# A change to a kernel

A Trainium2 kernel in raw Bass. Each change is traced through the code before it is run; then its result is given, and at the end why.

## The inputs

From the reference program:

~~~python
kernel_name = 'mk_gnn_resnorm_d4_gnn_r8_03eb74'
~~~

The reference program's inputs, by name, type and shape:

~~~text
x: float32 [1250, 1024]
src: int32 [21250]
dst: int32 [21250]
edge_type_8: int32 [21250]
L0_gnn_W: float32 [1024, 1024]
L0_gnn_b: float32 [1024]
L1_gnn_W_self0: float32 [1024, 1024]
L1_gnn_W_neigh0: float32 [1024, 1024]
L1_gnn_b0: float32 [1024]
L1_gnn_W_self1: float32 [1024, 1024]
L1_gnn_W_neigh1: float32 [1024, 1024]
L1_gnn_b1: float32 [1024]
L2_gnn_rms_w: float32 [1024]
L2_gnn_W_down: float32 [1024, 256]
L2_gnn_Wl: float32 [256, 256]
L2_gnn_Wr: float32 [256, 256]
L2_gnn_att: float32 [4, 64]
L2_gnn_W_up: float32 [256, 1024]
L3_gnn_weight: float32 [8, 1024, 1024]
L3_gnn_root: float32 [1024, 1024]
L3_gnn_bias: float32 [1024]
L3_gnn_w_gate: float32 [2048, 1024]
L3_gnn_b_gate: float32 [1024]
~~~

## The kernel

This version passes the check below. Parts that the changes do not touch are left out, as marked.

~~~python
from contextlib import ExitStack
import concourse.bass as bass
from concourse import mybir
F32 = mybir.dt.float32
F32R = mybir.dt.float32r
F16 = mybir.dt.float16
I32 = mybir.dt.int32
ALU = mybir.AluOpType
ACT = mybir.ActivationFunctionType
AX = mybir.AxisListType
N = 1250
D = 1024
# ... lines 13 to 49 left out
        self.h, self.step, self.n, self.at, self.total = h, step, 0, {}, 0
    def tick(self, *key):
        self.n += self.step
        self.at[key] = self.n
        return self.h, self.step
# ... lines 55 to 72 left out
    def at(self, *key):
        return self.tiles[self.of.get(key, 0)]
# ... lines 75 to 95 left out
def program(nc, x, xt, src, dst, ety, w0, b0, ws0, wn0, bb0, ws1, wn1, bb1, rmsw, wdown, wl, wr, att, wup, wupt,
            wrel, wslab, root, bias, wgate, bgate, out):
    ctx = ExitStack()
    with ctx:
        def at(name, shape, dt, kb):
            return nc.alloc_sbuf_tensor_at(name, shape, dt, offset=BASE + int(kb * KB))
# ... lines 102 to 118 left out
        XD = dram("XD", (2, 128, NT, D), F16)
# ... lines 120 to 129 left out
        P, V, A, G = steps("tensor_done"), steps("vector_done"), steps("scalar_done"), steps("gpsimd_done")
# ... lines 131 to 143 left out
        xw_out, ww_out = [landed(f"xw_out{i}") for i in range(3)], [landed(f"ww_out{i}") for i in range(2)]
        slab_w, u_out = [landed(f"slab_w{i}") for i in range(6)], [landed(f"u_out{i}") for i in range(NU)]
        u_in, v_in, xd_out, xd_in = [landed(f"u_in{i}") for i in range(4)], landed("v_in"), landed("xd_out"), landed("xd_in")
        xd_first = landed("xd_first")
        rows_in, em_put = [landed(f"rows_in{i}") for i in range(2)], landed("em_put")
        em_in, bd_in = [landed(f"em_in{i}") for i in range(2)], [landed(f"bd_in{i}") for i in range(2)]
        wu_in, x2_in, bg_in, acc_in = landed("wu_in"), landed("x2_in"), landed("bg_in"), landed("acc_in")
        ws_in, gd_out, gd_in = [landed(f"ws_in{i}") for i in range(6)], landed("gd_out"), landed("gd_in")
        tr_in, w3_in = [landed(f"tr_in{i}") for i in range(NA)], [landed(f"w3_in{i}") for i in range(3)]
        xs_in, out_put = [landed(f"xs_in{i}") for i in range(3)], [landed(f"out_put{i}") for i in range(8)]
        psum = Banks([ctx.enter_context(nc.psum_tensor(f"ps{i}", [128, 512], F32)) for i in range(8)], P.h)
        ident = at("ident", [128, 128], F32, 0)
        lmask = at("lmask", [128, 128], F32, 0.5)
        neg = at("neg", [128, 250], F32, 2)
        zero_w = at("zero_w", [128, N], F32, 200.46875)
        bc = at("bc", [128, D], F32, 3)
        ei = at("ei", [EP, 3, ET], I32, 7)
        cnt = at("cnt", [EP, 2, ET], F32, 9)
        adr = at("adr", [EP, 2, ET], I32, 10.375)
        ef = at("ef", [EP, 3, ET], F32, 11.75)
        key = at("key", [EP, 2, ET], F32, 13.75)
        dup = at("dup", [EP, 2, ET], F32, 15.125)
        tt = [at(f"tt{i}", [128, 256], F32, 11.75 + i) for i in range(5)]
        trash_i = at("trash_i", [128, 2], I32, 17.5)
        trash = at("trash", [128, 2], F32, 17.53125)
        onesf = at("onesf", [128, 2], F32, 17.59375)
        rw = at("rw", [128, 8], F32, 17.625)
        brel = at("brel", [128, 8], F32, 17.65625)
        bg = at("bg", [128, 8], F32, 17.6875)
        ident16 = at("ident16", [128, 128], F16, 17.71875)
        deg = at("deg", [128, 10], F32, 17.96875)
        dis = at("dis", [128, 10], F32, 18.03125)
        dinv = at("dinv", [128, 10], F32, 18.09375)
        rms = at("rms", [128, 10], F32, 18.15625)
        t10 = at("t10", [128, 10], F32, 18.21875)
        mvb = at("mvb", [128, NT, 2], F32, 18.28125)
        rsd = at("rsd", [128, NT], F32, 18.375)
        vpe = at("vpe", [128, NT], F32, 18.4375)
        nmr = at("nmr", [128, NT], F32, 18.5)
        stb = at("stb", [128, NT, 4, 6], F32, 18.5625)
        onesb = at("onesb", [128, 128], F32R, 18.5625)
        O = 19.5
        eqj = at("eqj", [EP, 8, EP], F16, O + 186.25)
        wt = at("wt", [128, 8, D], F32, O + 40)
        upt = at("upt", [128, 8, 256], F32, O + 137)
        ups = at("ups", [128, 2, 8, 256], F32R, O + 145)
        vf = [at(f"vf{i}", [128, 512], F32, O + 161 + 2 * i) for i in range(3)]
        wmean = at("wmean", [128, 256], F32, O + 167)
        rf = [at(f"rf{i}", [128, 512], F32, O + 168 + 2 * i) for i in range(6)]
        sf = [at(f"sf{i}", [128, 2, 512], F32R, O + 112 + 4 * i) for i in range(6)]
        xin = at("xin", [128, 8, N], F32, O + 72)
        yraw = at("yraw", [128, NT, D], F32, O)
        bp = at("bp", [128, NT, N], F32R, O + 137)
        slab = [at(f"slab{i}", [128, N], F32, O + 111.5 + 5 * i) for i in range(5)]
        dgj = at("dgj", [128, 2, 128], F32, O + 120)
        dgp = at("dgp", [128, 2, NT], F32, O + 121)
        yhi = at("yhi", [128, NT, D], F32R, O + 40)
        ylo = at("ylo", [128, NT, D], F32R, O + 80)
        xT = at("xT", [128, 8, N], F32, O)
        xtl = at("xtl", [128, 8, N], F32R, O)
        xth = at("xth", [128, 8, N], F32R, O + 39.25)
        am = at("am", [128, NT, N], F32R, O + 78.5)
        zt = [at(f"zt{i}", [128, D], F32, kb) for i, kb in enumerate((3, 11.75, O + 128, O + 132))]
        hhi = at("hhi", [128, NT, 256], F32R, O + 127.5)
        hlo = at("hlo", [128, NT, 256], F32R, O + 137.5)
        wb = [at(f"wb{i}", [128, 2, 8, 256], F32R, O + 147.5 + 16 * i) for i in range(2)]
        wp = [at(f"wp{i}", [128, 8, 128], F32, O + 179.5 + 4 * i) for i in range(2)]
        lt = [at(f"lt{i}", [128, D], F32, O + 163.5 + 4 * i) for i in range(NL)]
        zl = [at(f"zl{i}", [128, D], F32, kb) for i, kb in enumerate(
            (11.75, O + 147.5, O + 151.5, O + 155.5, O + 159.5, O + 179.5, O + 183.5))]
        t3 = [at("t31", [128, 256], F32, 1), at("t32", [128, 256], F32, 2), tt[4]]
        wd = at("wd", [128, 8, 256], F32, O + 127.5)
        wlr = at("wlr", [128, 2, 2, 256], F32, O + 135.5)
        xd = at("xd", [128, 2, N], F32, O + 94.5)
        wds = at("wds", [128, 2, 8, 256], F32R, O + 78.5)
        xlx = at("xlx", [128, NT, 4, 65], F32, O + 150)
        xrn = at("xrn", [128, NT, 256], F32, O + 160.25)
        atb = at("atb", [128, 256], F32, O + 171)
        zg = at("zg", [128, NT, 256], F32, O + 139.5)
        ed = at("ed", [128, NT, 4], F32, O + 187.5)
# ... lines 224 to 230 stand in the diff
        sw = [at(f"sw{i}", [128, 512], F32, O + 172.25 + 2 * ((i + 2) % 6)) for i in range(6)]
        sl = [at(f"sl{i}", [128, 2, 512], F32R, kb) for i, kb in enumerate(
            [O + v for v in (103.5, 107.5, 160.25, 164.25, 86.5, 90.5, 94.5, 98.5, 78.5, 82.5)] + [11.75])]
        ue = [at(f"ue{i}", [128, 512], F32, kb) for i, kb in enumerate((1, 3, 5, O + 168.25))]
        wmx = at("wmx", [128, 16 * NBR], F32, 17)
        rsx = at("rsx", [128, NBR, NT], F32, 17.25)
        sc = at("sc", [128, NBR], F32, 17.40625)
        smx = at("smx", [128, NBR + 1], F32, 17.4375)
        gl = [at(f"gl{i}", [EP, NB, 256], F32, O + 129 + 5 * i) for i in range(2)]
        gr = [at(f"gr{i}", [EP, NB, 256], F32, O + 139 + 5 * i) for i in range(2)]
        ee = at("ee", [EP, ET, 4], F32, O + 184.5)
        eb = [at(f"eb{i}", [128, N, 4], F32, O + 19.75 * i) for i in range(2)]
        pb = [at(f"pb{i}", [128, N], F32, O + 40 + 4.90625 * i) for i in range(6)]
        pt = [at(f"pt{i}", [128, 4, 128], F32, O + 128 + 2 * i) for i in range(NPT)]
        gn = at("gn", [128, NT, 256], F32, O + 160.25)
        gT = at("gT", [128, 2, N], F32, O + 170.25)
        wu = at("wu", [128, 2, D], F32, O + 180.25)
        mx = at("mx", [128, 2, 4], F32, O + 69.5)
        rd = at("rd", [128, 2, 4], F32, O + 69.5625)
        nb = [at(f"nb{i}", [128, N], F32, 1 + 5 * i) for i in range(2)]
        z3 = [at(f"z3{i}", [128, D], F32, O + 4 * i) for i in range(NT)]
        back, mid = (O + 40, O) if NBR % 2 == 0 else (O, O + 40)
        mh = at("mh", [128, 8, 640], F32R, mid)
        ml = at("ml", [128, 8, 640], F32R, mid + 20)
        xhb = at("xhb", [128, NT, D], F16, back)
        xob = at("xob", [128, NT, D], F16, back + 20)
        x3p = [[at(f"x3p{i}{t}", [128, D], F16, (O + 4 * (i - 1) if i else 13) + 2 * t) for t in range(2)] for i in range(NT)]
        a16 = [at(f"a16{i}", [128, NT, 640], F16, O + 80 + 12.5 * i) for i in range(2)]
        acc = at("acc", [128, 8, N], F32, O + 121)
        wraw = [at(f"wraw{i}", [128, 8, 128], F32, O + 160.25 + 4 * i) for i in range(3)]
        whl = [at(f"whl{i}", [128, 2, 8, 128], F32R, O + (105, 113, 172.25)[i]) for i in range(3)]
        ar = [at(f"ar{i}", [128, 640], F32, 1 + 2.5 * i) for i in range(NA)]
        tmp = [at(f"tmp{i}", [128, 384], F32, 8.5 + 1.5 * i) for i in range(3)]
        ib = at("ib", [128, 640], F32, O + 180.25)
        rsb = at("rsb", [128, N], F32, O + 182.75)
        gs = at("gs", [128, 2, 2, 640], F32R, O + 93)
        gsh = at("gsh", [128, 2, N], F32R, O + 160.25)
        gsl = at("gsl", [128, 2, N], F32R, O + 170.25)
        ws = [at(f"ws{i}", [128, 2, 2, 128], F32R, O + 93 + 2 * i) for i in range(6)]
        vv = at("vv", [128, 2, 2, D], F32R, O + 105)
# ... lines 271 to 277 stand in the diff
        zz = [at(f"zz{i}", [128, 384], F32, 13 + 1.5 * i) for i in range(3)]
        xs = [at(f"xs{i}", [128, 640], F32, 1 + 2.5 * i) for i in range(3)]
        gw = [at(f"wt{i}", [128, 2, 2, 128], F32R, O + (103, 180.25)[i]) for i in range(2)]
        sage_weights = ((wn0, ws0), (wn1, ws1))
        diag = EM.rearrange("a (b h) -> (a b) h", h=4)
        heads = [(i, h) for i in range(NT) for h in range(4)]
        tiles2 = [t[o] for t in (root, wgate[1]) for o in range(8)]
        tiles3 = [wrel[rel, o] for h, rel in HALVES[BH:] for o in range(8)] + [wgate[0][o] for _ in range(2) for o in range(8)]
        TILES = [[[5 * h, 5 * h + 1, 5 * h + 2], [5 * h + 3, 5 * h + 4]] for h in range(2)]
        def groups_of(k0):
            return list(range(4 * k0, min(4 * k0 + 4, NT)))
        def four(ps, r):
            return ps[:, :].rearrange("p (m c) -> p m c", m=4)[:, :, 0:r]
        def tensor(pe):
            w = Waits(pe)
            psum.start()
            def sum_of(ap, pairs):
                for q, (l, r) in enumerate(pairs):
                    i = pe.matmul(ap, l, r, start=(q == 0), stop=(q == len(pairs) - 1))
                return i
            def turn(ps, blocks):
                for o, i, q in blocks:
                    ins = pe.transpose(o, i, q)
                return ins
            def equal_keys(n, ts):
                ps = psum.take("eq", n, ts[0], n=5)
                w.wait_ge(*V("key"))
                w.wait_ge(*G("const"))
                w.wait_ge(*psum.empty("eq", n, ts[0]))
                for m, t in enumerate(ts):
                    i = pe.matmul(ps[0:EP, EP * m:EP * m + EP], key[:, n, t:t + 1].broadcast_to([EP, EP]),
                                  ident[0:EP, 0:EP], start=True, stop=True)
                i.then_inc(*P.tick("eq", n, ts[0]))
            def project(n):
                i, j = n // 2, n % 2
                r, c = ROWS[i], slice(512 * j, 512 * j + 512)
                ps = psum.take("y", n, n=5)
                w.wait_ge(*paced[0]("w0"))
                w.wait_ge(*paced[1]("w0"))
                w.wait_ge(*psum.empty("y", n))
                sum_of(ps[0:r, :], [(xin[:, k, 128 * i:128 * i + r], wt[:, k, c]) for k in range(8)]).then_inc(*P.tick("y", n))
            def fold(q):
                g, k = q // 8, q % 8
                w.wait_ge(*V("sf", q))
                for m in range(2):
                    c = slice(128 * m, 128 * m + 128)
                    if k == 0:
                        ps = psum.take("fold", g, m, b=5 + (2 * g + m) % 3)
                        w.wait_ge(*psum.empty("fold", g, m))
                    ps, t = psum.at("fold", g, m), sf[q % 6]
                    pe.matmul(ps[:, :], ups[:, 0, k, c], t[:, 0, :], start=(k == 0), stop=False)
                    pe.matmul(ps[:, :], ups[:, 0, k, c], t[:, 1, :], start=False, stop=False)
                    i = pe.matmul(ps[:, :], ups[:, 1, k, c], t[:, 0, :], start=False, stop=(k == 7))
                    if k == 7:
                        i.then_inc(*P.tick("fold", g, m))
                    elif m == 1:
                        i.then_inc(*P.tick("sf", q))
                if k == 7:
                    P.at["sf", q] = P.n
            for ts, _ in DUP0:
                equal_keys(0, ts)
            ps = psum.take("wmean", n=5)
            w.wait_ge(*up_in("up"))
            w.wait_ge(*psum.empty("wmean"))
            sum_of(ps[:, 0:256], [(onesf[:, 0:1].broadcast_to([128, 128]), upt[:, k, :]) for k in range(8)]).then_inc(*P.tick("wmean"))
            more = iter(DUP1)
            for n in range(20):
                project(n)
                for ts, _ in [g for _, g in zip(range(3), more)]:
                    equal_keys(1, ts)
                for q in FOLD[n]:
                    fold(q)
            rs = [psum.take("rowsum", c, b=5 + c) for c in range(3)]
            for k in range(NT):
                r = ROWS[k]
                if k == 0:
                    for c in range(3):
                        w.wait_ge(*psum.empty("rowsum", c))
                w.wait_ge(*V("onesb"))
                w.wait_ge(*V("bp", k))
# ... lines 358 to 596 left out
            def count(n, h, av):
                for c, (o0, cn) in enumerate(HC[h]):
                    ps = psum.take("cnt", n, c)
                    w.wait_ge(*V("ones_h"))
                    w.wait_ge(*psum.empty("cnt", n, c))
                    sum_of(ps[:, 0:cn], [(ones_h[0:ROWS[k], :], av[0:ROWS[k], k, o0:o0 + cn])
# ... lines 603 to 691 left out
        def vector(dve):
# ... lines 693 to 930 left out
                    turned_rows("hT", 0)
                for q in range(4):
                    for i in range(NT):
                        r = ROWS[i]
                        if q == 0 and i + 1 < NT:
                            if layer == 0:
                                split_x1(i + 1)
                            else:
                                turned_rows("hT", i + 1)
                        w.wait_ge(*A("hhi", layer, q, i))
                        t = psum.taken_out(V, "hn", layer, q, i)
                        dve.tensor_tensor(hlo[0:r, i, :], psum.at("hn", layer, q, i)[0:r, 0:256],
                                          hhi[0:r, i, :].bitcast(F32), ALU.subtract).then_inc(*t)
                        if q == 0 and i == 8:
                            low_weights(layer, 1, 0)
                    V.at["hlo", layer, q] = V.n
                    for i in range(NT):
                        if layer == 0:
                            finish_inner(q, i)
                        else:
                            finish_outer(q, i)
                        if i == 3 and q < 3:
                            low_weights(layer, 0, q + 1)
                    if q < 3:
                        low_weights(layer, 1, q + 1)
            for i in range(NT):
                turned_rows("x2T", i)
                if i == 3:
                    w.wait_ge(*wd_in("atb"))
                    w.wait_ge(*P("so", 1, 3, 9))
                    dve.tensor_tensor(wd[:, :, :], wd[:, :, :], rw[:, :, None].broadcast_to([128, 8, 256]),
                                      ALU.mult).then_inc(*V.tick("wd"))
                    w.wait_ge(*A("wds"))
                    dve.tensor_tensor(wds[:, 1, :, :], wd[:, :, :], wds[:, 0, :, :].bitcast(F32),
                                      ALU.subtract).then_inc(*V.tick("wds"))
            w.wait_ge(*V.now())
            dve.tensor_tensor(t10[:, :], rsd[:, :], rsd[:, :], ALU.mult).then_inc(*V.tick())
            w.wait_ge(*V.now())
            dve.tensor_tensor(t10[:, :], t10[:, :], mvb[:, :, 1], ALU.mult).then_inc(*V.tick())
            w.wait_ge(*V.now())
            dve.tensor_scalar(out=vpe[:, :], in0=t10[:, :], scalar1=RMS_EPS, scalar2=None, op0=ALU.add).then_inc(*V.tick("rmsv"))
            rsqrt(dve, w, rms[:, :], vpe[:, :], t10[:, :], "rms")
            w.wait_ge(*V.now())
            w.wait_ge(*P("x2T", 9, 1))
            for s in x2_out:
                w.wait_ge(*s("last"))
            dve.memset(xlx[:, :, :, 64:65], 1.0).then_inc(*V.tick())
            def low2(n):
                w.wait_ge(*A("w2", n))
                dve.tensor_tensor(whl2[n % 3][:, 1, :, :], wraw2[n % 3][:, :, :], whl2[n % 3][:, 0, :, :].bitcast(F32),
                                  ALU.subtract).then_inc(*V.tick("w2", n))
            low2(0)
            low2(1)
            for i in range(NT):
                r, ps = ROWS[i], psum.at("xlr", i)
                w.wait_ge(*P("xlr", i))
                dve.tensor_scalar(out=xlx[0:r, i, :, 0:64], in0=ps[0:r, 0:256].rearrange("p (h d) -> p h d", h=4),
                                  scalar1=rms[0:r, i:i + 1], scalar2=None, op0=ALU.mult).then_inc(*V.tick())
                t = psum.taken_out(V, "xlr", i)
                V.at["xlr", i] = V.n
                dve.tensor_scalar(out=xrn[0:r, i, :], in0=ps[0:r, 256:512], scalar1=rms[0:r, i:i + 1], scalar2=None,
                                  op0=ALU.mult).then_inc(*t)
            w.wait_ge(*A("xd"))
            for i0, i1 in ((0, 5), (5, 9), (9, 10)):
                r, m = ROWS[i0], i1 - i0
                zf = zg[0:r, i0:i1, :].rearrange("p m f -> p (m f)")
                w.wait_ge(*V.now())
                for i in range(i0, i1):
                    dve.tensor_tensor(zg[0:r, i, :].rearrange("p (h d) -> p h d", h=4), xlx[0:r, i, :, 0:64],
                                      xrn[0:r, i, :].rearrange("p (h d) -> p h d", h=4), ALU.add).then_inc(*V.tick())
                w.wait_ge(*V.now())
                dve.scalar_tensor_tensor(out=zf, in0=zf, scalar=0.2, in1=zf, op0=ALU.mult, op1=ALU.max).then_inc(*V.tick())
                w.wait_ge(*V.now())
                dve.tensor_tensor(zg[0:r, i0:i1, :], zg[0:r, i0:i1, :], atb[0:r, None, :].broadcast_to([r, m, 256]),
                                  ALU.mult).then_inc(*V.tick())
                w.wait_ge(*V.now())
                t = V.tick("ed")
                for i in range(i0, i1):
                    V.at["ed", i] = V.n
                dve.tensor_reduce(out=ed[0:r, i0:i1, :].rearrange("p m h -> p (m h)"),
# ... lines 1011 to 1017 stand in the diff
                pv, a = psum.at("wat", n)[:, 0:256].rearrange("p (g c) -> p g c", g=2), n % 2
                w.wait_ge(*A("wb_t", n))
                dve.tensor_tensor(wb_t[a][:, 1, :, :], pv, wb_t[a][:, 0, :, :].bitcast(F32), ALU.subtract).then_inc(
                    *psum.taken_out(V, "wat", n))
                V.at["wb_t", n] = V.n
            def low_slab(q):
                t = sl[q % NS]
                w.wait_ge(*A("slab", q))
                dve.tensor_tensor(t[:, 1, :], sw[q % 6][:, :], t[:, 0, :].bitcast(F32), ALU.subtract).then_inc(*V.tick("slab", q))
                dve.tensor_reduce(out=wmx[:, q:q + 1], in_=sw[q % 6][:, :], axis=AX.X, op=ALU.max,
                                  apply_absolute_value=True).then_inc(*V.tick("wmx", q))
            for b, t0 in enumerate(range(0, ET, NB)):
                a, m = b % 2, min(NB, ET - t0)
                zl_, zr_, to = gl[a][:, 0:m, :], gr[a][:, 0:m, :], ee[:, t0:t0 + m, :].rearrange("p m h -> p (m h)")
                w.wait_ge(*rows_in[a](b))
                dve.tensor_tensor(zl_, zl_, zr_, ALU.add).then_inc(*V.tick())
                w.wait_ge(*V.now())
                dve.scalar_tensor_tensor(out=zr_.rearrange("p m f -> p (m f)"), in0=zl_.rearrange("p m f -> p (m f)"),
                                         scalar=0.2, in1=zl_.rearrange("p m f -> p (m f)"), op0=ALU.mult,
                                         op1=ALU.max).then_inc(*V.tick())
                w.wait_ge(*V.now())
                dve.tensor_tensor(zl_, zr_, atb[0:EP, None, :].broadcast_to([EP, m, 256]), ALU.mult).then_inc(*V.tick())
                w.wait_ge(*V.now())
                dve.tensor_reduce(out=to, in_=zl_.rearrange("p m (h d) -> p (m h) d", h=4), axis=AX.X,
                                  op=ALU.add).then_inc(*V.tick("ee", b))
                for n in range(16):
                    if SPLIT_WA[n] == b:
                        beside(n)
                    if SPLIT2[n] == b and n >= 3:
                        low2(n)
                for q in range(16 * NBR):
                    if SPLIT_SLAB[q] == b:
                        low_slab(q)
            w.wait_ge(*V.now())
            dve.tensor_reduce(out=smx[:, 0:NBR], in_=wmx[:, :].rearrange("p (r q) -> p r q", r=NBR), axis=AX.X,
                              op=ALU.max).then_inc(*V.tick("smx"))
            V.at["s8",] = V.n
            def maxima(i, h):
                r, a = ROWS[i], i % 2
                w.wait_ge(*em_in[a](i))
                if i >= 2:
                    w.wait_ge(*A("exp", i - 2, 3))
                dve.tensor_reduce(out=mx[0:r, a, h:h + 1], in_=eb[a][0:r, :, h], axis=AX.X, op=ALU.max,
                                  negate=True).then_inc(*V.tick("mx", i, h))
            def weigh_late(i):
                r, a, n = ROWS[i], i % 2, (4 * i + 3) % 6
                w.wait_ge(*A("exp", i, 3))
                w.wait_ge(*bd_in[a](i))
                dve.tensor_tensor(pb[n][0:r, :], pb[n][0:r, :], nb[a][0:r, :], ALU.mult).then_inc(*V.tick("weighed", i, 3))
            def normalise(i):
                r, a = ROWS[i], i % 2
                pv = psum.at("att", i)[0:r, 0:260].rearrange("p (h c) -> p h c", h=4)
                w.wait_ge(*P("att", i, 3))
                dve.tensor_scalar(out=rd[0:r, a, :], in0=pv[:, :, 64], scalar1=1e-16, scalar2=None, op0=ALU.add).then_inc(*V.tick())
                w.wait_ge(*V.now())
                dve.reciprocal(rd[0:r, a, :], rd[0:r, a, :]).then_inc(*V.tick())
                w.wait_ge(*V.now())
                t = psum.taken_out(V, "att", i)
                V.at["gn", i] = V.n
                dve.tensor_tensor(gn[0:r, i, :].rearrange("p (h d) -> p h d", h=4), pv[:, :, 0:64],
                                  rd[0:r, a, :, None].broadcast_to([r, 4, 64]), ALU.mult).then_inc(*t)
            w.wait_ge(*P("wat", 15))
            for s in (xl_out, ed_out, *xw_out, *ww_out):
                w.wait_ge(*s("last"))
            for h in range(4):
                maxima(0, h)
            for g, (i, h) in enumerate(heads):
                r = ROWS[i]
                n = (3 * g + 2) % NPT
                ps = psum.at("pt", i, h, 2)
                w.wait_ge(*P("pt", i, h, 2))
                if 3 * g + 2 >= NPT:
                    w.wait_ge(*P("att", *heads[(3 * g + 2 - NPT) // 3]))
                dve.tensor_copy(pt[n][0:128, 0:1, 0:r], four(ps, r)[0:128, 0:1]).then_inc(*V.tick())
                t = psum.taken_out(V, "pt", i, h, 2)
                V.at["pt", i, h] = V.n
                dve.tensor_copy(pt[n][0:98, 1:2, 0:r], four(ps, r)[0:98, 1:2]).then_inc(*t)
                if h == 1:
                    weigh_late(i)
                if i + 1 < NT:
                    maxima(i + 1, h)
                if h == 2 and i > 0:
                    normalise(i - 1)
            normalise(9)
            V.at["s9",] = V.n
            w.wait_ge(*P("s9"))
            w.wait_ge(*A("s9"))
            w.wait_ge(*A("gT", 9))
            for s in em_in:
                w.wait_ge(*s("last"))
            w.wait_ge(*wu_in("wu"))
            def rest_x3(tiles):
                for q in tiles:
                    r = ROWS[q]
                    w.wait_ge(*A("xh", q))
                    dve.scalar_tensor_tensor(out=x3p[q][1][0:r, :], in0=z3[q][0:r, :], scalar=XS, in1=x3p[q][0][0:r, :],
                                             op0=ALU.mult, op1=ALU.subtract).then_inc(*V.tick("xo", q))
            def low_up(r):
                w.wait_ge(*A("v", r))
                dve.tensor_tensor(vv[:, 1, :, :], vv[:, 1, :, :].bitcast(F32), vv[:, 0, :, :].bitcast(F32),
                                  ALU.subtract).then_inc(*V.tick("v", r))
            w.wait_ge(*x2_in("x2"))
            for i in range(NT):
                r = ROWS[i]
                for j in range(2):
                    c = slice(512 * j, 512 * j + 512)
                    w.wait_ge(*P("z3", i, j))
                    dve.tensor_tensor(z3[i][0:r, c], psum.at("z3", i, j)[0:r, :], z3[i][0:r, c], ALU.add).then_inc(
                        *psum.taken_out(V, "z3", i, j))
                    w.wait_ge(*V.now())
                    dve.bn_stats(stb[0:r, i, j, :], z3[i][0:r, c]).then_inc(*V.tick())
                aggregate(i, 2)
                if i == 9:
                    w.wait_ge(*A("gs"))
                    w.wait_ge(*gd_out("gd"))
                    dve.tensor_tensor(gsl[:, :, :], gT[:, :, :], gsh[:, :, :].bitcast(F32), ALU.subtract).then_inc(*V.tick("gs"))
                if i in (4, 9):
                    rstd(dve, w, "rs3", i - 4, i + 1)
            low_up(0)
            w.wait_ge(*P("smx"))
            dve.tensor_reduce(out=smx[0:NBR, NBR:NBR + 1], in_=psum.at("smx")[0:NBR, 0:128], axis=AX.X, op=ALU.max).then_inc(
                *psum.taken_out(V, "smx"))
            w.wait_ge(*V.now())
            dve.tensor_scalar(out=smx[0:NBR, NBR:NBR + 1], in0=smx[0:NBR, NBR:NBR + 1], scalar1=1e-30, scalar2=1.0 / YS,
                              op0=ALU.max, op1=ALU.mult).then_inc(*V.tick())
            w.wait_ge(*V.now())
            dve.reciprocal(smx[0:NBR, NBR:NBR + 1], smx[0:NBR, NBR:NBR + 1]).then_inc(*V.tick("scale"))
            for h in range(2):
                for o in range(8):
                    n = 8 * h + o
                    if h == 1 and o == 0:
                        w.wait_ge(*P("sc"))
                        dve.tensor_copy(sc[:, :], psum.at("sc")[:, 0:NBR]).then_inc(*psum.taken_out(V, "sc"))
                        w.wait_ge(*V.now())
                        for r in range(NBR):
                            dve.tensor_scalar(out=rsx[:, r, :], in0=rsd[:, :], scalar1=sc[:, r:r + 1], scalar2=None,
                                              op0=ALU.mult).then_inc(*V.tick("rsx"))
                    for o0, cn in HC[h]:
                        av = acc[:, o, 640 * h + o0:640 * h + o0 + cn]
                        w.wait_ge(*acc_in("root"))
                        w.wait_ge(*P("root", n, o0))
                        t = psum.taken_out(V, "root", n, o0)
                        V.at["root", n] = V.n
                        dve.tensor_tensor(av, psum.at("root", n, o0)[:, 0:cn], av, ALU.add).then_inc(*t)
                    if n < 10 and n % 2:
                        rest_x3([n // 2])
            w.wait_ge(*P("root", 15, 384))
            def low3(s):
# ... lines 1166 to 1172 stand in the diff
                dve.tensor_tensor(gs[:, 1, :, 0:u], graw[:, :, 0:u], gs[:, 0, :, 0:u].bitcast(F32),
                                  ALU.subtract).then_inc(*V.tick("gs3", h))
            turn = [0]
            def build(r):
                def rest(i, j):
                    a, rk = (2 * i + j) % 2, ROWS[i]
                    w.wait_ge(*A("yh", r, i, j))
                    t = V.tick("yo", r, i, j)
                    V.at["yo", r] = V.n
                    dve.scalar_tensor_tensor(out=yy[r % 2][0:rk, i, j, 1, :], in0=ty[a][0:rk, :], scalar=rsx[0:rk, r, i:i + 1],
                                             in1=yy[r % 2][0:rk, i, j, 0, :], op0=ALU.mult, op1=ALU.subtract).then_inc(*t)
                for i in range(NT):
                    w.wait_ge(*u_in[2 * (r % 2) + i // 5](r))
                    for j in range(2):
                        a, rk = j, ROWS[i]
                        w.wait_ge(*P("y3", r, i, j))
                        if i > 0:
                            w.wait_ge(*V("yo", r, i - 1, j))
                        t = psum.taken_out(V, "y3", r, i, j)
                        V.at["yt", r, i, j] = V.n
                        dve.tensor_tensor(ty[a][0:rk, :], psum.at("y3", r, i, j)[0:rk, :], uu[r % 2][0:rk, i, j, :],
                                          ALU.add).then_inc(*t)
                        if (i, j) != (0, 0):
                            rest(*((i, 0) if j else (i - 1, 1)))
                rest(NT - 1, 1)
            def places(n, rel, h):
                for c, (o0, cn) in enumerate(HC[h]):
                    w.wait_ge(*P("cnt", n, c))
                    w.wait_ge(*V.now())
                    dve.tensor_scalar(out=ib[:, o0:o0 + cn], in0=psum.at("cnt", n, c)[:, 0:cn], scalar1=1.0,
                                      scalar2=sc[:, rel:rel + 1] if n < BH else XS, op0=ALU.max, op1=ALU.mult).then_inc(
                        *psum.taken_out(V, "cnt", n, c))
                    w.wait_ge(*V.now())
                    dve.reciprocal(ib[:, o0:o0 + cn], ib[:, o0:o0 + cn]).then_inc(*V.tick())
            def add_to_acc(n, rel, h, o):
                for c, (o0, cn) in enumerate(HC[h]):
                    q = turn[0] % 3
                    turn[0] += 1
                    av = acc[:, o, 640 * h + o0:640 * h + o0 + cn]
                    w.wait_ge(*P("wm", n, o, c))
                    w.wait_ge(*V.now())
                    dve.tensor_tensor(tmp[q][:, 0:cn], psum.at("wm", n, o, c)[:, 0:cn], ib[:, o0:o0 + cn],
                                      ALU.mult).then_inc(*psum.taken_out(V, "wm", n, o, c))
                    w.wait_ge(*V.now())
                    if rel == 0:
                        w.wait_ge(*bg_in("bg"))
                        w.wait_ge(*G("root", 8 * h + o))
                        dve.scalar_tensor_tensor(out=av, in0=tmp[q][:, 0:cn], scalar=brel[:, o:o + 1], in1=av, op0=ALU.add,
                                                 op1=ALU.add).then_inc(*V.tick())
                    else:
                        dve.tensor_tensor(av, tmp[q][:, 0:cn], av, ALU.add).then_inc(*V.tick())
            w.wait_ge(*xd_first("x3", 0))
            build(0)
            rest_x3(range(5, NT))
            for n, (h, rel) in enumerate(HALVES[0:BH]):
                places(n, rel, h)
                for o in range(8):
                    add_to_acc(n, rel, h, o)
                    if o == 3 and n in UP_AT:
                        low_up(UP_AT[n])
                    if o == 4 and n == BH - 1:
                        low3(0)
                        low3(1)
                if n % 2 == 0 and rel + 1 < NBR:
                    build(rel + 1)
            for n, (h, rel) in enumerate(HALVES):
                if n < BH:
                    continue
                for f in range(8):
                    for c, (o0, cn) in enumerate(HC[h]):
                        w.wait_ge(*A("mh", n, f, c))
                        t = psum.taken_out(V, "agg", n, f, c)
                        V.at["ml", n, f, c] = V.n
                        dve.tensor_tensor(ml[:, f, o0:o0 + cn], psum.at("agg", n, f, c)[:, 0:cn],
                                          mh[:, f, o0:o0 + cn].bitcast(F32), ALU.subtract).then_inc(*t)
                    if f == 0:
                        places(n, rel, h)
                for o in range(8):
                    s = 8 * (n - BH) + o
                    add_to_acc(n, rel, h, o)
# ... lines 1253 to 2233 left out
~~~

## The check

Each version is built for the chip and then run in the instruction-level simulator with its race detector on. The run must end, and the outputs must be finite and agree with the reference within bounds. A version can fail by a data race, a semaphore race, a deadlock, NaN or inf, wrong values, a read of memory that it has not written, or a refusal by the build. The simulator fills memory that was never written with NaN and refuses most reads of bytes that still belong to an earlier tile.

## Change 1, to the kernel above

~~~diff
--- before.py
+++ after.py
@@ -224,7 +224,6 @@
         wraw2 = [at(f"wraw2{i}", [128, 8, 128], F32, O + 172.25 + 4 * i) for i in range(3)]
         whl2 = [at(f"whl2{i}", [128, 2, 8, 128], F32R, O + 78.5 + 8 * i) for i in range(3)]
         wus = at("wus", [128, 2, 8, 256], F32R, O + 111.5)
-        ones = at("ones", [128, 128], F32, 0.5)
         xw_t = [at(f"xw_t{i}", [128, 418], F32, 1 + 1.65625 * i) for i in range(3)]
         wa_t = at("wa_t", [128, 256], F32, 6)
         wb_t = [at(f"wb_t{i}", [128, 2, 2, 128], F32R, 11.75 + 2 * i) for i in range(2)]
@@ -271,7 +270,7 @@
         uu = [at(f"uu{i}", [128, NT, 2, 512], F32, O + 40 - 40 * i) for i in range(2)]
         yy = [at(f"yy{i}", [128, NT, 2, 2, 512], F16, O + 40 - 40 * i) for i in range(2)]
         ty = [at(f"ty{i}", [128, 512], F32, 13 + 2 * i) for i in range(2)]
-        ones_h = at("ones_h", [128, 128], F16, O + 187.75)
+        ones_h = at("ones_h", [128, 128], F16, 0.5)
         graw = at("graw", [128, 2, 640], F32, O + 88)
         on = [at(f"on{i}", [128, D], F32, O + 80 + 4 * i) for i in range(2)]
         on_end = [at(f"on_end{i}", [128, D], F32, mid + 4 * i) for i in range(5)]
@@ -1011,7 +1010,7 @@
                                   in_=zg[0:r, i0:i1, :].rearrange("p m (h d) -> p (m h) d", h=4), axis=AX.X,
                                   op=ALU.add).then_inc(*t)
             low2(2)
-            dve.memset(ones[:, :], 1.0).then_inc(*V.tick("ones"))
+            dve.memset(ones_h[:, :], 1.0).then_inc(*V.tick("ones_h"))
             for s in (*t_out, *t_in):
                 w.wait_ge(*s("last"))
             def beside(n):
@@ -1166,7 +1165,6 @@
                 w.wait_ge(*A("w3", s))
                 dve.tensor_tensor(whl[s % 3][:, 1, :, :], wraw[s % 3][:, :, :], whl[s % 3][:, 0, :, :].bitcast(F32),
                                   ALU.subtract).then_inc(*V.tick("w3", s))
-            dve.tensor_copy(ones_h[:, :], ones[:, :]).then_inc(*V.tick("ones_h"))
             def load_g(h):
                 u = HW[h]
                 w.wait_ge(*A("gs3", h))
~~~

### Trace

1. Hunks in order.
 - Hunk 1 drops the tile `ones`, [128, 128] F32 at 0.5 KiB.
 - Hunk 2 moves `ones_h`, [128, 128] F16, from O + 187.75 to 0.5.
 - Hunk 3 points the mid-kernel DVE memset at `ones_h` and renames its tick from "ones" to "ones_h".
 - Hunk 4 removes the late `tensor_copy` and its tick "ones_h". No PSUM bank or DMA semaphore is touched.

2. Bytes of the new tile. The old `ones` took 128 * 4 = 512 B, so 0.5 to 1.0 KiB. The new `ones_h` takes 128 * 2 = 256 B, so 0.5 to 0.75 KiB, a subset. The left neighbour `ident` is 512 B from 0 and ends at 0.5. The right neighbours `t31`, `xw_t[0]`, `ue[0]`, `nb[0]`, `ar[0]` and `xs[0]` all begin at 1. Of the printed allocations only `lmask` (0.5 to 1.0) shares the range.

3. Can a late reader of `lmask` meet the memset? The memset stands at the same place, after `low2(2)`, and writes a subset of what the passing memset wrote. Any `lmask` reader ordered before the old write is ordered before the new one by the same preceding waits. A later reader of `lmask` would have found ones there already. The change opens no new pair here.

4. Lifetime. Formerly the bytes had to survive only to the copy, before `build(0)`; now they must survive to the last count. Who writes 0.5 to 0.75 KiB after that point?
 - Low tiles of that phase are `ar[i]` at 1 + 2.5i, `tmp[i]` at 8.5 + 1.5i, `ty` at 13 and 15, `zz` at 13 to 17.5, `xs` at 1 + 2.5i, and `x3p[0]` at 13 and 15.
 - Small tiles `wmx`, `rsx`, `sc`, `smx` and `rsd` lie at 17 and above.
 - `acc`, `mh`, `ml`, `a16`, `gs` and `uu` all lie at O or above. None reaches below 1 KiB, so the longer lifetime meets no printed writer.

5. Operands. `dve.memset(ones_h[:, :], 1.0)` writes F16 in SBUF; the 4-byte write rule concerns PSUM only. The start is a multiple of 2 bytes, and 1.0 is exact in F16. The matmul operand `ones_h[0:ROWS[k], :]` keeps its dtype and shape, so at k = 0 it has 128 rows, in the middle 128, and at k = 9 it has 1250 - 1152 = 98. All 128 partitions are filled. The counts come out unchanged.

6. Who orders the first read? `count` issues `w.wait_ge(*V("ones_h"))` before `sum_of`. The key now belongs to the memset's own increment, so the wait covers the write that fills the tile. The name has exactly one tick, as before.

7. The wait is now met much earlier. Previously it also placed the PE after `w.wait_ge(*P("root", 15, 384))` and the root additions on DVE. Does `count` need that? It writes the bank from "cnt", n, c, guarded by `psum.empty("cnt", n, c)`, which follows the previous tenant's `taken_out`. It reads `av`, a tile whose arrival wait belongs to the left-out caller; the copy never touched it. Nothing printed leans on the old value for another buffer. Lines 603 to 691 are unseen and are not guessed at.

8. Semaphore totals. The vector program has one tick fewer. Later targets are taken from `V.at` and `V.n`, filled by `tick`, so they fall by one together with the increments. Say the memset gives value m: "ones_h" is m, and the following "wat" and "slab" values are as before; only values after the removed copy shift. No printed constant holds a vector count.

9. Neighbours of the removed copy on DVE. Before it comes the wait on "root", 15, 384; after it come `xd_first("x3", 0)` and `build(0)`. The first ops of `build(0)` read PSUM "y3" and `uu`, and write `ty`, each behind its own P and `u_in` wait. The overlap of `ty` at 13 with `x3p[0]` is guarded by `xd_first`, which remains. The removed copy had no wait line of its own.

10. Are there leftover uses of `ones` or `V("ones")`? The printed text has none after hunks 3 and 4. In `tensor`, the printed wait names are "ones_h" and "onesb", and the broadcast of ones uses `onesf`. A use in lines 358 to 596 cannot be excluded, but nothing printed shows one.

11. Weighing. No fault appears in space, order or operand rules. The riskiest new access is the PE read of `ones_h` at 0.5 KiB in late counts, closed by `w.wait_ge(*V("ones_h"))` and by the absence of any printed tile between 0.5 and 1 KiB except the dead `lmask`. The forecast is a pass, with the unseen users of the old name as the remaining risk.

Verdict before the run: it passes the check (chance of passing: 92 in 100).

### Result

The version passed the check. It also gave the right result on a Trainium2 chip.

## Why change 1 passed

A near version read memory that it had not written, or went out of bounds:

~~~text
RuntimeError: Attempt to read data for sbuf tensor ones_h_288 (id: 245) accessed memory that's potentially conflicting with
  - wu_216 (line 101, 
~~~

From that version to this one:

~~~diff
--- before.py
+++ after.py
@@ -225,5 +225,4 @@
         whl2 = [at(f"whl2{i}", [128, 2, 8, 128], F32R, O + 78.5 + 8 * i) for i in range(3)]
         wus = at("wus", [128, 2, 8, 256], F32R, O + 111.5)
-        ones = at("ones", [128, 128], F32, 0.5)
         xw_t = [at(f"xw_t{i}", [128, 418], F32, 1 + 1.65625 * i) for i in range(3)]
         wa_t = at("wa_t", [128, 256], F32, 6)
@@ -272,5 +271,5 @@
         yy = [at(f"yy{i}", [128, NT, 2, 2, 512], F16, O + 40 - 40 * i) for i in range(2)]
         ty = [at(f"ty{i}", [128, 512], F32, 13 + 2 * i) for i in range(2)]
-        ones_h = at("ones_h", [128, 128], F16, O + 187.75)
+        ones_h = at("ones_h", [128, 128], F16, 0.5)
         graw = at("graw", [128, 2, 640], F32, O + 88)
         on = [at(f"on{i}", [128, D], F32, O + 80 + 4 * i) for i in range(2)]
~~~

The risk is lifetime. The tile is now filled once, by `dve.memset(ones_h[:, :], 1.0)` before the edge work, and must stay intact until the last `count`. The line that keeps it right is `ones_h = at("ones_h", [128, 128], F16, 0.5)`: 256 B at 0.5 to 0.75 KiB. Of the printed tiles only `lmask` shares those bytes, and the next ones start at 1 KiB.

The near version left the tile at O + 187.75, ending at O + 188. There `wu`, `[128, 2, D]` F32, takes 8 KiB from O + 180.25 to O + 188.25 and covers it whole. The load of `wu` is not printed, but it must come after the early memset: the edge loop after the memset writes `ee` at O + 184.5, inside `wu`, and DVE waits on `wu_in("wu")` only after the attention loop. The message names both `ones_h` and `wu` on a read of `ones_h`; the reader is likely the count matmul with `ones_h[0:ROWS[k], :]`.

In the kernel before the change the late `tensor_copy` protected the tile. It stood behind the waits on "z3" and `P("root", 15, 384)` and wrote `ones_h` after `wu` had landed, while the source `ones` was safe at 0.5.

The deciding rule is the check's: most reads of bytes that still belong to another tile are refused, the read of `ones_h` in the near version among them. The overlap comes from the code.

The trace in hindsight. The forecast was right. Step 4 decided it: it asked who writes 0.5 to 0.75 KiB during the longer lifetime and found no printed tile there. Step 6 closed the order by the memset's own tick. The trace never recounted the old address, so it missed that the move in hunk 2 is what makes the early fill possible. 

Step 10 rested on left-out lines for other uses of `ones`; the successful build and run settle that. Step 7 left the caller of `count` open, and the passing run settles it for the simulator. Step 11's "dead `lmask`" was a guess, since its readers are not printed; the passing result fits it. The chip run separately gave right results.

To carry over. When a constant's fill is moved earlier in a kernel with hand-placed addresses, compute its byte range and list every tile loaded over it between the new fill and the last read; an address that was free late may be covered in between.
